# Per-tile loading of the complete expert weights (gate, up and down) with a narrower tile table, and DRAM-to-DRAM padding of the row lists

A Trainium2 kernel in raw Bass, reviewed for correctness before it was run.

## The reference

~~~python
import numpy as np
import jax
import jax.numpy as jnp
def _softmax(x, axis=-1):
    return jax.nn.softmax(x, axis=axis)
def _gelu(x):
    return jax.nn.gelu(x, approximate=True)
def _silu(x):
    return jax.nn.silu(x)
def _sigmoid(x):
    return jax.nn.sigmoid(x)
def _layernorm(x, axis=-1, eps=1e-05):
    m = jnp.mean(x, axis=axis, keepdims=True)
    v = jnp.var(x, axis=axis, keepdims=True)
    return (x - m) / jnp.sqrt(v + eps)
def _scatter_add(tgt, idx, src, axis=0):
    return tgt.at[idx].add(src)
def _segment_sum(src, seg, n):
    return jax.ops.segment_sum(src, seg, n)
kernel_name = 'mk_flamingo_gated_d1_seqx_r8_08fc00'
def setup_inputs(seed: int=0):
    np.random.seed(seed)
    _w = jnp.asarray
    def _rec_inputs():
        import jax
        import jax.numpy as jnp
        _rk = jax.random.key(seed)
        x = 7.22e-05 + 1 * jax.random.normal(jax.random.fold_in(_rk, 1), (64, 128, 128), jnp.float32)
        _lenS = 128 - jax.random.randint(jax.random.fold_in(_rk, 7), (64,), 0, max(1, 128 // 4) + 1, jnp.int32)
        _lenS2 = 77 - jax.random.randint(jax.random.fold_in(_rk, 8), (64,), 0, max(1, 77 // 4) + 1, jnp.int32)
        _ctx_768P = jax.random.normal(jax.random.fold_in(_rk, 11), (64, 16, 96), jnp.float32)
        _ctx_768c = jax.random.dirichlet(jax.random.fold_in(_rk, 511), 0.3 * jnp.ones((16,), jnp.float32), (64, 77))
        _ctx_768t = jnp.einsum('bsk,bkd->bsd', _ctx_768c, _ctx_768P)
        _ctx_768t = _ctx_768t * jax.lax.rsqrt(jnp.mean(jnp.square(_ctx_768t)) + 1e-12) * 0.953939
        ctx_768 = -0.000191848 + 0.999787 * (_ctx_768t + 0.3 * jax.random.normal(jax.random.fold_in(_rk, 611), (64, 77, 96), jnp.float32))
        _g = jax.random.normal(jax.random.fold_in(_rk, 9001), (2, 1), jnp.float32)
        _g = jnp.sign(_g) * jnp.maximum(jnp.abs(_g), 1.0) + (_g == 0) * 1.0
        g_xattn = _g[0]
        g_ffn = _g[1]
        return (x, ctx_768, g_xattn, g_ffn)
    x, ctx_768, g_xattn, g_ffn = _rec_inputs()
    def _L0_xattn_setup():
        import jax, jax.numpy as jnp
        import numpy as np
        NUM_HEADS = 16
        CLAMP = 10000.0
        key = jax.random.key(seed)
        ks = jax.random.split(key, 8)
        B, Nq, Nkv, Cq, Ckv = (4, 256, 256, 128, 96)
        s_q = 1.0 / np.sqrt(Cq)
        s_kv = 1.0 / np.sqrt(Ckv)
        return {'query': jax.random.normal(ks[0], (B, Nq, Cq), jnp.float32), 'key_value': jax.random.normal(ks[1], (B, Nkv, Ckv), jnp.float32), 'Wq': jax.random.normal(ks[2], (Cq, Cq), jnp.float32) * s_q, 'bq': jnp.zeros((Cq,), jnp.float32), 'Wk': jax.random.normal(ks[3], (Ckv, Cq), jnp.float32) * s_kv, 'bk': jnp.zeros((Cq,), jnp.float32), 'Wv': jax.random.normal(ks[4], (Ckv, Cq), jnp.float32) * s_kv, 'bv': jnp.zeros((Cq,), jnp.float32), 'Wo': jax.random.normal(ks[5], (Cq, Cq), jnp.float32) * s_q, 'bo': jnp.zeros((Cq,), jnp.float32)}
    _L0_xattn_all = _L0_xattn_setup()
    _L0_xattn_in = {k: v for k, v in _L0_xattn_all.items() if k in ('Wq', 'bq', 'Wk', 'bk', 'Wv', 'bv', 'Wo', 'bo')}
    del _L0_xattn_all
    def _L0_ffn_setup():
        import jax, jax.numpy as jnp
        import numpy as np
        TOPK = 4
        key = jax.random.key(seed)
        ks = jax.random.split(key, 9)
        B, T, D = (4, 256, 128)
        E, H = (32, 128)
        HS = H * TOPK
        s = lambda k, shape, fan: jax.random.normal(k, shape, dtype=jnp.float32) / np.sqrt(fan)
        return {'x': jax.random.normal(ks[0], (B, T, D), dtype=jnp.float32), 'router_w': s(ks[1], (E, D), D), 'router_bias': jnp.zeros((E,), dtype=jnp.float32), 'gate_w': s(ks[2], (E, H, D), D), 'up_w': s(ks[3], (E, H, D), D), 'down_w': s(ks[4], (E, D, H), H), 'sgate_w': s(ks[5], (HS, D), D), 'sup_w': s(ks[6], (HS, D), D), 'sdown_w': s(ks[7], (D, HS), HS)}
    _L0_ffn_all = _L0_ffn_setup()
    _L0_ffn_in = {k: v for k, v in _L0_ffn_all.items() if k in ('router_w', 'router_bias', 'gate_w', 'up_w', 'down_w', 'sgate_w', 'sup_w', 'sdown_w')}
    del _L0_ffn_all
    return {'x': x, 'ctx_768': ctx_768, 'g_xattn': g_xattn, 'g_ffn': g_ffn, 'L0_xattn_Wq': _L0_xattn_in['Wq'], 'L0_xattn_bq': _L0_xattn_in['bq'], 'L0_xattn_Wk': _L0_xattn_in['Wk'], 'L0_xattn_bk': _L0_xattn_in['bk'], 'L0_xattn_Wv': _L0_xattn_in['Wv'], 'L0_xattn_bv': _L0_xattn_in['bv'], 'L0_xattn_Wo': _L0_xattn_in['Wo'], 'L0_xattn_bo': _L0_xattn_in['bo'], 'L0_ffn_router_w': _L0_ffn_in['router_w'], 'L0_ffn_router_bias': _L0_ffn_in['router_bias'], 'L0_ffn_gate_w': _L0_ffn_in['gate_w'], 'L0_ffn_up_w': _L0_ffn_in['up_w'], 'L0_ffn_down_w': _L0_ffn_in['down_w'], 'L0_ffn_sgate_w': _L0_ffn_in['sgate_w'], 'L0_ffn_sup_w': _L0_ffn_in['sup_w'], 'L0_ffn_sdown_w': _L0_ffn_in['sdown_w']}
def reference(x, ctx_768, g_xattn, g_ffn, L0_xattn_Wq, L0_xattn_bq, L0_xattn_Wk, L0_xattn_bk, L0_xattn_Wv, L0_xattn_bv, L0_xattn_Wo, L0_xattn_bo, L0_ffn_router_w, L0_ffn_router_bias, L0_ffn_gate_w, L0_ffn_up_w, L0_ffn_down_w, L0_ffn_sgate_w, L0_ffn_sup_w, L0_ffn_sdown_w):
    import jax
    import jax.numpy as jnp
    def _L0_xattn_ref(query, key_value, Wq, bq, Wk, bk, Wv, bv, Wo, bo):
        import jax, jax.numpy as jnp
        import numpy as np
        NUM_HEADS = 16
        CLAMP = 10000.0
        B, Nq, Cq = query.shape
        Nkv = key_value.shape[1]
        H = NUM_HEADS
        D = Cq // H
        scale = D ** (-0.5)
        q = (query @ Wq + bq).reshape(B, Nq, H, D).transpose(0, 2, 1, 3)
        k = (key_value @ Wk + bk).reshape(B, Nkv, H, D).transpose(0, 2, 1, 3)
        v = (key_value @ Wv + bv).reshape(B, Nkv, H, D).transpose(0, 2, 1, 3)
        attn = jnp.einsum('bhqd,bhkd->bhqk', q, k) * scale
        attn = jnp.clip(attn, -CLAMP, CLAMP)
        attn = jax.nn.softmax(attn, axis=-1)
        attn = jnp.where(jnp.any(jnp.isnan(attn)), jnp.asarray(1.0 / Nkv, attn.dtype), attn)
        x = jnp.einsum('bhqk,bhkd->bqhd', attn, v).reshape(B, Nq, Cq)
        return x @ Wo + bo
    def _L0_ffn_ref(x, router_w, router_bias, gate_w, up_w, down_w, sgate_w, sup_w, sdown_w):
        import jax, jax.numpy as jnp
        import numpy as np
        TOPK = 4
        B, T, D = x.shape
        flat = x.reshape(B * T, D)
        logits = flat.astype(jnp.float32) @ router_w.T + router_bias
        scores = jax.nn.softmax(logits, axis=-1)
        topk_scores, topk_idx = jax.lax.top_k(scores, TOPK)
        topk_scores = topk_scores / jnp.clip(topk_scores.sum(axis=-1, keepdims=True), 1e-12, None)
        h = jax.nn.silu(jnp.einsum('nd,ehd->neh', flat, gate_w)) * jnp.einsum('nd,ehd->neh', flat, up_w)
        expert_out = jnp.einsum('neh,edh->ned', h, down_w)
        sel = jnp.take_along_axis(expert_out, topk_idx[:, :, None], axis=1)
        out = (sel * topk_scores.astype(flat.dtype)[:, :, None]).sum(axis=1)
        out = out + jax.nn.silu(flat @ sgate_w.T) * (flat @ sup_w.T) @ sdown_w.T
        return out.reshape(B, T, D)
    x = x + jnp.tanh(g_xattn[0]) * _L0_xattn_ref(_layernorm(x, axis=-1), ctx_768, L0_xattn_Wq, L0_xattn_bq, L0_xattn_Wk, L0_xattn_bk, L0_xattn_Wv, L0_xattn_bv, L0_xattn_Wo, L0_xattn_bo)
    x = x + jnp.tanh(g_ffn[0]) * _L0_ffn_ref(_layernorm(x, axis=-1), L0_ffn_router_w, L0_ffn_router_bias, L0_ffn_gate_w, L0_ffn_up_w, L0_ffn_down_w, L0_ffn_sgate_w, L0_ffn_sup_w, L0_ffn_sdown_w)
    return x
_drawn_inputs = setup_inputs
def setup_inputs(seed=0):
    import zlib
    import numpy as np
    out = dict(_drawn_inputs(seed))
    spreads = {'L0_xattn_bq': (0.0, 0.1),
     'L0_xattn_bk': (0.0, 0.1),
     'L0_xattn_bv': (0.0, 0.1),
     'L0_xattn_bo': (0.0, 0.1),
     'L0_ffn_router_bias': (0.0, 0.1)}
    factors = {}
    for name, (base, spread) in spreads.items():
        noise = np.random.default_rng([zlib.crc32(name.encode()), seed]).standard_normal(out[name].shape)
        drawn = base * np.exp(spread * noise) if base else spread * noise
        out[name] = jnp.asarray(drawn.astype(out[name].dtype))
    for name, factor in factors.items():
        out[name] = (out[name] * factor).astype(out[name].dtype)
    return out
~~~

## The kernel before

This version passed the check below.

Parts that the change does not touch are left out, as marked.

~~~python
from contextlib import ExitStack
import concourse.bass as bass
from concourse import mybir
F32 = mybir.dt.float32
BF16 = mybir.dt.bfloat16
U32 = mybir.dt.uint32
I32 = mybir.dt.int32
ALU = mybir.AluOpType
ACT = mybir.ActivationFunctionType
AX_X = mybir.AxisListType.X
B, T, D = 64, 128, 128
NKV, CKV = 77, 96
NH = 16
HD = D // NH
CLAMP = 10000.0
EPS = 1e-5
E, H = 32, 128
TOPK = 4
HS = 512
NS = HS // 128
TOKENS = B * T
CHUNKS = B // 4
EARLY = 1
MID = 10
ROW = D + 2
STRIDE = TOKENS + 128
DUMMY = E * STRIDE
XROWS = DUMMY + 128
TILES = 288
U3 = 18
X_PARTS = (2, 14, 16, 32)
TG = TILES // U3
EAT = 20
TW = EAT + U3 + 6
EHALF = 12
PER = 2
DEEP = 3
UNIT_AT = (1, 5, 9, 13)
PADS_SP = 16
NOWHERE = 1 << 20
C_ID, C_TRI, C_ONE, C_IOTA, C_EOFF, C_T, C_DEST, C_STEP, C_PADD, C_P, C_MASK, C_IND, C_TIND, C_END = (
    0, 128, 256, 384, 416, 448, 469, 473, 477, 478, 479, 483, 491, 499)
W_Q, W_O, W_R, W_SG, W_SU, W_SD, W_END = 0, 128, 256, 288, 800, 1312, 1824
V_RB, V_BO, V_BQ, V_GX, V_GF, V_END = 0, 32, 160, 161, 162, 163
GH = 4
NG = NH // GH
GK = GH * NKV
CH = GK // 128
TAIL = GK - 128 * CH
FILLS = NG * CH // 4 + 1
GC = GH * HD + GH
GS = 4 * GC
def build(nc, x, ctxT, wkv, wts, vecs, consts, gu, dn, out):
    x_rows = nc.dram_tensor("x_rows", (XROWS, ROW), F32).ap()
    y_rows = nc.dram_tensor("y_rows", (TOKENS * TOPK, D), F32).ap()
    tab_dram = nc.dram_tensor("tab_dram", (TG, TW), I32).ap()
    with ExitStack() as stack:
        def sb(name, shape, dt=F32):
            return stack.enter_context(nc.sbuf_tensor(name, shape, dt))
        def sem(name):
            return stack.enter_context(nc.semaphore(name))
        def sems(name, n=2):
            return [sem(f"{name}{i}") for i in range(n)]
        cst = sb("cst", [128, C_END])
        w = sb("w", [128, W_END])
        vec = sb("vec", [128, V_END])
        wkv_sb = sb("wkv_sb", [CKV + 1, 2 * D])
        moe = sb("moe", [128, 16 * TOPK * D])
        w_t = moe[:, 0:U3 * 2 * H].rearrange("p (u c) -> p u c", u=U3)
        w_dn = sb("w_dn", [128, E * D])
        x_all = sb("x_all", [128, B * D])
        x2T_all = sb("x2T_all", [128, TOKENS])
        x2T = sb("x2T", [128, T])
        tg = sb("tg", [128, 2])
        eps = sb("eps", [128, 1])
        bq_s = sb("bq_s", [128, 1])
        bias2 = sb("bias2", [128, D])
        tri = sb("tri", [128, 128], BF16)
        ones = sb("ones", [128, 128], BF16)
# ... lines 80 to 119 left out
        slot = sb("slot", [128, 2, TOPK], U32)
        dest = sb("dest", [128, 2, TOPK])
        cnt = sb("cnt", [128, E])
        cnti = sb("cnti", [128, E], I32)
        ntilei = sb("ntilei", [128, E], I32)
        ntile = sb("ntile", [128, E])
        ends = sb("ends", [128, E])
        starts = sb("starts", [128, E])
        adj = sb("adj", [128, E])
        past = sb("past", [128, U3 + 3, E])
        et = sb("et", [128, U3 + 3])
        valid = sb("valid", [128, U3])
        oht = sb("oht", [128, U3, E])
        srow = sb("srow", [128, U3])
        trow = sb("trow", [128, U3])
        row2 = sb("row2", [128, U3])
        tab = sb("tab", [128, TW], I32)
        basei = sb("basei", [1, E], I32)
        tab_sb = sb("tab_sb", [1, TG * TW], I32)
        pad = sb("pad", [128, 8, ROW])
        xin = sb("xin", [128, U3, ROW])
        xT = sb("xT", [128, 2, 128])
        sg = sb("sg", [128, DEEP, H])
        hT = sb("hT", [128, DEEP, 128])
        y_sb = sb("y_sb", [128, U3, D])
        ssg = sb("ssg", [128, 2, 512])
        hs = sb("hs", [128, 2, 512])
        yld = moe[:, :].rearrange("p (s q k d) -> p s q k d", s=4, q=4, k=TOPK)
        ps = stack.enter_context(nc.psum_tensor("ps", [128, 8, 512], F32))
# ... lines 149 to 161 left out
        S = {n: sem(n) for n in names.split()}
# ... lines 163 to 196 left out
        def tile_done(eng, places, n, u):
            need(eng, places[u % len(places)], n[u // len(places) + 3])
        def after(ins, places, n, u):
            count = n[u // len(places) + 3]
            return ins._wait_ge(places[u % len(places)], count)
        def bodies(body, fori):
            body(0, first=True)
# ... lines 204 to 206 left out
                body(3 * t + 3)
            with fori(TG - 3, TG - 1) as j:
                body(j, chunk=EARLY + MID + 1 - TG + j)
            body(TG - 1, last=True)
        def numbers(eng, numbers_sb, at, n, top):
            return nc.values_load_multi_w_load_instructions(
                numbers_sb[0:1, bass.ds(at, n)], engines=[eng.engine], min_val=0, max_val=top,
                skip_runtime_bounds_check_because="the table is computed within its bounds")[1]
        def padding(first):
            return x_rows[bass.ds(first, 128), :].rearrange("(p r) d -> p (r d)", r=8)
        block = stack.enter_context(nc.Block())
        @block.sync
        def _(sp):
            xv = x.rearrange("b t d -> t b d")
            def load_x(q):
                first, n = sum(X_PARTS[:q]), X_PARTS[q]
                sp.dma_start(x_all[:, first * D:(first + n) * D].rearrange("p (b d) -> p b d", d=D),
                             xv[:, first:first + n, :]).then_inc(s_x[q], 16)
            def load_ctx(m, u):
                sp.dma_start(ctx_sb[:, u, :], ctxT[:, bass.ds(m * NKV, NKV)]).then_inc(ctx_in[u], 16)
            load_x(0)
            sp.dma_start(vec[:, :], vecs).then_inc(s_vec, 16)
            sp.dma_start(cst[:, :], consts).then_inc(s_cst, 16)
            sp.dma_start(wkv_sb[:, :], wkv).then_inc(s_wkv, 16)
            load_ctx(0, 0)
            sp.dma_start(w[:, 0:W_SG], wts[:, 0:W_SG]).then_inc(s_w, 16)
            load_ctx(1, 1)
            load_x(1)
            sp.wait_ge(s_pad, 3)
            sp.dma_start(x_rows[DUMMY:DUMMY + 128, :], pad[:, 0, :]).then_inc(t_padded, 16)
            half = E * H
            later = {0: lambda: load_x(2),
                     1: lambda: load_x(3),
                     B - 4: lambda: sp.dma_start(w[:, W_SG:], wts[:, W_SG:]).then_inc(s_moe, 16),
                     B - 3: lambda: sp.dma_start(w_dn[:, :], dn).then_inc(s_moe, 16)}
            def step(i, u, has):
                if has(2) and not (isinstance(i, int) and i < 0):
                    need(sp, kv_p, i + 1)
                    load_ctx(i + 2, u)
                if isinstance(i, int) and i in later:
                    later[i]()
            pipeline(sp, step)
            sp.wait_ge(t_basei, 1)
            def paddings(e):
                for first in numbers(sp, basei, 4 * e, 4, XROWS - 128):
                    sp.dma_start(padding(first), pad[0:16, :, :].rearrange("p r d -> p (r d)")).then_inc(t_padded, 16)
            with sp.Fori(0, PADS_SP // 4) as e:
                paddings(e)
            sp.wait_ge(t_load, 16)
            sp.wait_ge(t_padded, 16 * (PADS_SP + 1))
            sp.wait_ge(t_padded2, 16 * (E - PADS_SP))
            for u in range(2):
                sp.wait_ge(sent[u], 64 * (B // 2))
            def load_tiles(j, begin=0, end=U3):
                firsts = numbers(sp, tab_sb, j * TW + begin, end - begin, XROWS - 128)
                es = numbers(sp, tab_sb, j * TW + EAT + begin, end - begin + 3, E - 1)
                for u in range(begin, end):
                    need(sp, y_sent[u], 16 * j)
                    sp.dma_start(w_t[:, u, :], gu[:, bass.ds(es[u - begin + 3] * (2 * H), 2 * H)]).then_inc(xin_in[u], 16)
                    sp.dma_start(xin[:, u, :], x_rows[bass.ds(firsts[u - begin], 128), :]).then_inc(xin_in[u], 16)
            load_tiles(0, 0, 4)
            load_tiles(0, 4, U3)
            with sp.Fori(1, TG) as j:
                load_tiles(j)
            for u in range(U3):
                sp.wait_ge(y_sent[u], 16 * TG)
            yv = y_rows.rearrange("(t p k) d -> p t (k d)", p=T, k=TOPK)
            outv = out.rearrange("b t d -> t b d")
            def load_y(c, v):
                if c >= 4:
                    sp.wait_ge(acc_d, c - 3)
# ... lines 278 to 287 left out
                store(c, c % 2)
                if c + 4 < CHUNKS:
                    load_y(c + 4, c % 4)
            for v in range(2):
                sp.wait_ge(out_sent[v], 16 * (CHUNKS // 2))
        @block.gpsimd
        def _(pool):
            pool.wait_ge(s_cst, 16)
            nc.gpsimd.tensor_copy(dest[:, 1, :], cst[:, C_DEST:C_DEST + TOPK]).then_inc(s_dest0, 1)
            nc.gpsimd.memset(pad[:, :, :], 0.0).then_inc(s_pad, 1)
            pool.wait_ge(s_pad, 1)
            nc.gpsimd.tensor_copy(pad[:, :, D:D + 1].rearrange("p r o -> p (r o)").bitcast(U32),
                                  cst[:, C_PADD:C_PADD + 1].broadcast_to([128, 8])).then_inc(s_pad, 2)
            pool.wait_ge(s_b2g, 1)
            pool.wait_ge(s_dest0, 1)
            def step(i, u, has):
                o = 1 - u
                if isinstance(i, int) and i in (-2, 0, 3):
                    for q in {-2: (0,), 0: (1,), 3: (2, 3)}[i]:
                        pool.wait_ge(s_x[q], 16)
                if has(0):
                    need_first(pool, xn_d, i + 1)
                    xi = x_all[:, bass.ds(i * D, D)]
                    nc.gpsimd.tensor_tensor(xi, xi, bias2[:, :], ALU.add).then_inc(xb_d, 1)
                if has(2):
                    m = i + 2
# ... lines 314 to 316 left out
                    nc.gpsimd.tensor_tensor(xc[:, :], x_all[:, bass.ds(m * D, D)],
                                            mv1[:, u, 0:1].broadcast_to([128, D]), ALU.subtract).then_inc(xc_d, 1)
                    need(pool, xc_d, m + 1)
                    nc.gpsimd.tensor_tensor(xn[:, u, :], xc[:, :], rs1[:, u:u + 1].broadcast_to([128, D]),
                                            ALU.mult).then_inc(xn_d, 1)
                if has(-3):
                    m, v = i - 3, o
                    need(pool, pos_d, m + 1)
                    nc.gpsimd.tensor_tensor(prod[:, :, :], onehot[:, :, :],
                                            pos[:, :].unsqueeze(1).broadcast_to([128, TOPK, E]),
                                            ALU.mult).then_inc(prod_d, 1)
                    need(pool, sent[v], upto(m, v, 64))
                    need_first(pool, dest_d, m)
# ... lines 330 to 332 left out
                    nc.gpsimd.tensor_tensor(dest[:, v, :], dest[:, 1 - v, :], cst[:, C_STEP:C_STEP + TOPK],
                                            ALU.add).then_inc(dest_d, 1)
                    need_first(pool, slot_d, m + 1)
                    for k in range(TOPK):
                        nc.gpsimd.indirect_dma_start(
                            x_rows, bass.IndirectOffsetOnAxis(ap=slot[:, v, k:k + 1], axis=0),
                            payload[:, v, k, :], None).then_inc(sent[v], 16)
            pipeline(pool, step)
            pool.wait_ge(t_tab, 2)
            pool.dma_start(tab_dram, tab[0:TG, :]).then_inc(t_store, 16)
            pool.wait_ge(t_store, 16)
            pool.dma_start(tab_sb[:, :], tab_dram.rearrange("(o n) k -> o (n k)", o=1)).then_inc(t_load, 16)
            def scatter(n, u):
                need_first(pool, y_d[u % PER], n[u // PER + 3])
                nc.gpsimd.indirect_dma_start(
                    y_rows, bass.IndirectOffsetOnAxis(ap=xin[:, u, D:D + 1].bitcast(U32), axis=0), y_sb[:, u, :], None,
                    bounds_check=TOKENS * TOPK - 1, oob_is_err=False).then_inc(y_sent[u], 16)
            with pool.Fori(0, TG) as j:
                n = counts(pool, j, U3 // PER)
# ... lines 352 to 354 left out
        def _(act):
# ... lines 356 to 362 left out
            def step(i, u, has):
# ... lines 364 to 434 left out
                if has(-2):
                    need(act, x2T_p, i - 1)
                    need(act, lg_p, i - 2)
                    nc.scalar.copy(x2T[:, :], ps_b[:, 0:T]).then_inc(x2T_d, 1)
                    nc.scalar.copy(x2T_all[:, bass.ds((i - 2) * T, T)], ps_b[:, 0:T]).then_inc(x2Ta_d, 1)
            pipeline(act, step)
            nc.scalar.preload_act_table(ACT.Silu)
            def ssilu(n, u):
                need(act, sg_p, 2 * n + 1)
                need(act, hs_d, n - 1)
                nc.scalar.activation(ssg[:, u % 2, :], bank[u % 2][:, :], ACT.Silu).then_inc(ssg_d, 1)
            act.wait_ge(t_basei, 1)
            for n in range(4 * EARLY):
                for first in numbers(act, basei, PADS_SP + 4 * n, 4, XROWS - 128):
                    act.dma_start(padding(first), pad[0:16, :, :].rearrange("p r d -> p (r d)")).then_inc(t_padded2, 16)
                ssilu(n, n % 4)
            def evac(n, u):
                tile_done(act, xT_p, n, u)
                nc.scalar.copy(xT[:, u % 2, :], ps_xT[:, 0:128]).then_inc(xT_d[u % PER], 1)
            def silu(n, u):
                tile_done(act, gu_p, n, u)
                nc.scalar.activation(sg[:, u % DEEP, :], ps_gu[u % 2][:, 0:H], ACT.Silu).then_inc(sg_d[u % PER], 1)
            def mixed_silu(c, k):
                unit = 4 * c + k
                need(act, sg_p, 2 * unit + 1)
                need(act, hs_d, unit - 1)
                nc.scalar.activation(ssg[:, k % 2, :], ps_g[:, :], ACT.Silu).then_inc(ssg_d, 1)
            def body(j, first=False, last=False, chunk=None):
                n = counts(act, j, U3 // PER + 1)
                for u in range(U3):
# ... lines 465 to 476 left out
        def _(dve):
# ... lines 478 to 481 left out
            dve.wait_ge(s_cst, 16)
            nc.vector.tensor_copy(tri[:, :], cst[:, C_TRI:C_TRI + 128]).then_inc(s_tri, 1)
            nc.vector.tensor_copy(ones[:, :], cst[:, C_ONE:C_ONE + 128]).then_inc(s_tri, 1)
            nc.vector.tensor_copy(base[:, 0, :], cst[:, C_EOFF:C_EOFF + E]).then_inc(s_base0, 1)
            dve.wait_ge(s_zero, 2)
            for n in range(2):
# ... lines 488 to 495 left out
            dve.wait_ge(s_tg, 1)
            nc.vector.tensor_scalar(bias2[:, :], vec[:, V_BO:V_BO + D], tg[:, 0:1], None, ALU.mult).then_inc(s_b2g, 1)
            dve.wait_ge(s_base0, 1)
            mask = cst[:, C_MASK:C_MASK + GH].unsqueeze(1).unsqueeze(3).broadcast_to([128, 2, GH, NKV])
            def step(i, u, has):
# ... lines 501 to 509 left out
                if has(2):
                    m = i + 2
                    nc.vector.bn_stats(st1[:, u, :], x_all[:, bass.ds(m * D, D)]).then_inc(st1_d, 1)
                if has(-2):
                    need(dve, rden_d, i - 1)
                    need(dve, oT_p, i - 2)
                    nc.vector.tensor_tensor(
                        o_sb[:, :].rearrange("p (g a d) -> p g a d", a=GH, d=HD),
                        ov[:, :, 0:GH * HD].rearrange("p g (a d) -> p g a d", a=GH),
                        rden[:, :].rearrange("p (g a) -> p g a", a=GH).unsqueeze(3).broadcast_to([128, NG, GH, HD]),
                        ALU.mult).then_inc(on_d, 1)
                if has(2):
                    need(dve, xn_d, i + 1)
# ... lines 523 to 558 left out
                if has(-3):
# ... lines 560 to 562 left out
                    nc.vector.tensor_tensor(onehot[:, :, :], iota.unsqueeze(1).broadcast_to([128, TOPK, E]),
                                            idxf[:, :].unsqueeze(2).broadcast_to([128, TOPK, E]),
                                            ALU.is_equal).then_inc(oh_d, 1)
                xi = x_all[:, bass.ds((i - 2) * D, D)] if has(-2) else None
                def difference(n):
# ... lines 568 to 573 left out
                if has(-2):
                    need(dve, y_p, i - 1)
                    need(dve, xb_d, i - 1)
                    nc.vector.scalar_tensor_tensor(out=xi, in0=ps_b[:, 0:D], scalar=tg[:, 0:1], in1=xi,
                                                   op0=ALU.mult, op1=ALU.add).then_inc(x1_d, 1)
                if has(0):
                    need(dve, mxc_d, i + 1)
# ... lines 581 to 585 left out
                if has(-3):
                    m, v = i - 3, o
                    need(dve, pre_p, m + 1)
                    need(dve, base_d, m)
                    nc.vector.tensor_tensor(pos[:, :], ps_b[:, 0:E], base[:, v, :], ALU.add).then_inc(pos_d, 1)
                    nc.vector.tensor_tensor(base[:, 1 - v, :], ps_b[:, E:2 * E], base[:, v, :],
                                            ALU.add).then_inc(base_d, 1)
                if has(-2):
                    need_first(dve, st2_d, i - 1)
# ... lines 595 to 600 left out
                if has(-2):
# ... lines 602 to 604 left out
                    nc.vector.tensor_scalar(payload[:, u, :, 0:D], xi.unsqueeze(1).broadcast_to([128, TOPK, D]),
                                            mv2[:, 0:1], rs2[:, :], ALU.subtract, ALU.mult).then_inc(x2_d, 1)
                if has(-3):
                    m, v = i - 3, o
# ... lines 609 to 611 left out
                    nc.vector.tensor_scalar(payload[:, v, :, D + 1:ROW].rearrange("p k o -> p (k o)"), e4[:, :], rse4[:, :], tg[:, 1:2],
                                            ALU.mult, ALU.mult).then_inc(gate_d, 1)
                    need(dve, slotf_d, m + 1)
                    nc.vector.tensor_copy(slot[:, v, :], slotf[:, :]).then_inc(slot_d, 1)
            pipeline(dve, step)
            def shared_hidden(n, u):
# ... lines 618 to 620 left out
                nc.vector.tensor_tensor(hs[:, u % 2, :], ssg[:, u % 2, :], bank[2 + u % 2][:, :],
                                        ALU.mult).then_inc(hs_d, 1)
            def take(c):
                for q in range(4):
                    xq = x_all[:, bass.ds((4 * c + q) * D, D)]
                    need(dve, sy_p, 16 * c + 12 + q + 1)
                    nc.vector.scalar_tensor_tensor(out=xq, in0=bank[4 + q][:, 0:D], scalar=tg[:, 1:2], in1=xq,
                                                   op0=ALU.mult, op1=ALU.add).then_inc(take_d, 1)
            steps = [0]
            def link(ins):
                steps[0] += 1
                ins.then_inc(t_step, 1)
# ... lines 633 to 637 left out
            link(nc.vector.tensor_scalar(cnti[:, :], cnt[:, :], 127.0, None, ALU.add))
            link(nc.vector.tensor_single_scalar(ntilei[:, :], cnti[:, :], 7, ALU.logical_shift_right))
            link(nc.vector.tensor_copy(ntile[:, :], ntilei[:, :]))
            link(nc.vector.tensor_tensor_scan(ends[:, :], cst[:, C_ONE:C_ONE + E], ntile[:, :], 0.0,
                                              ALU.mult, ALU.add))
            link(nc.vector.tensor_tensor(starts[:, :], ends[:, :], ntile[:, :], ALU.subtract))
            link(nc.vector.scalar_tensor_tensor(out=adj[:, :], in0=starts[:, :], scalar=-128.0,
                                                in1=cst[:, C_EOFF:C_EOFF + E], op0=ALU.mult, op1=ALU.add))
            link(nc.vector.memset(tab[:, U3:TW], 0))
            tnum = cst[:, C_T:C_T + U3 + 3]
            wide = [128, U3 + 3, E]
            link(nc.vector.tensor_tensor(past[:, :, :], tnum.unsqueeze(2).broadcast_to(wide),
                                         ends[:, :].unsqueeze(1).broadcast_to(wide), ALU.is_ge))
            link(nc.vector.reduce_sum(et[:, :], past[:, :, :], AX_X))
            nc.vector.tensor_scalar(tab[:, EAT:EAT + U3 + 3], et[:, :], float(E - 1), None, ALU.min).then_inc(t_tab, 1)
            shared_hidden(0, 0)
            half = [128, U3, E]
            link(nc.vector.tensor_scalar(valid[:, :], et[:, 3:], float(E), None, ALU.is_lt))
            link(nc.vector.tensor_tensor(oht[:, :, :], iota.unsqueeze(1).broadcast_to(half),
                                         et[:, 3:].unsqueeze(2).broadcast_to(half), ALU.is_equal))
            link(nc.vector.tensor_tensor(past[:, 0:U3, :], oht[:, :, :],
                                         adj[:, :].unsqueeze(1).broadcast_to(half), ALU.mult))
            link(nc.vector.reduce_sum(srow[:, :], past[:, 0:U3, :], AX_X))
            link(nc.vector.tensor_scalar(trow[:, :], tnum[:, 3:], 128.0, float(-DUMMY), ALU.mult, ALU.add))
            link(nc.vector.tensor_tensor(row2[:, :], trow[:, :], valid[:, :], ALU.mult))
            link(nc.vector.tensor_tensor(trow[:, :], row2[:, :], srow[:, :], ALU.add))
            nc.vector.tensor_scalar(tab[:, 0:U3], trow[:, :], float(DUMMY), None, ALU.add).then_inc(t_tab, 1)
            for n in range(1, 4 * EARLY):
                shared_hidden(n, n % 4)
                if n % 4 == 0:
                    take(n // 4 - 1)
            take(EARLY - 1)
            def hidden(n, u):
                tile_done(dve, sg_d, n, u)
                nc.vector.tensor_tensor(hT[:, u % DEEP, :], sg[:, u % DEEP, :], ps_gu[u % 2][:, H:2 * H],
                                        ALU.mult).then_inc(hT_d[u % PER], 1)
            def result(n, u):
                tile_done(dve, dn_p, n, u)
                nc.vector.tensor_scalar(y_sb[:, u % U3, :], ps_dn[u % 2][:, 0:D], xin[:, u % U3, D + 1:ROW], None,
                                        ALU.mult).then_inc(y_d[u % PER], 1)
            def mixed_hidden(c, k):
                unit = 4 * c + k
                need(dve, ssg_d, unit + 1)
                need(dve, sg_p, 2 * unit + 2)
                need(dve, sy_p, 4 * (unit - 1))
                nc.vector.tensor_tensor(hs[:, k % 2, :], ssg[:, k % 2, :], ps_u[:, :], ALU.mult).then_inc(hs_d, 1)
            def mixed_take(c):
                xs = x_all[:, bass.ds(c * 4 * D, 4 * D)]
                need(dve, sy_p, 16 * c + 16)
                nc.vector.scalar_tensor_tensor(out=xs, in0=ps_y[:, :], scalar=tg[:, 1:2], in1=xs,
                                               op0=ALU.mult, op1=ALU.add).then_inc(take_d, 4)
            def body(j, first=False, last=False, chunk=None):
                n = counts(dve, j, U3 // PER)
                for u in range(U3):
# ... lines 692 to 701 left out
            def combine(c):
# ... lines 703 to 705 left out
                two, one = yld[:, c % 4, :, 0:2, :], yld[:, c % 4, :, 0, :]
                nc.vector.tensor_tensor(two, two, yld[:, c % 4, :, 2:4, :], ALU.add).then_inc(half_d, 1)
                dve.wait_ge(half_d, 2 * c + 1)
                nc.vector.tensor_tensor(one, one, yld[:, c % 4, :, 1, :], ALU.add).then_inc(half_d, 1)
                dve.wait_ge(half_d, 2 * c + 2)
                nc.vector.tensor_tensor(xs, xs, one, ALU.add).then_inc(acc_d, 1)
            late = EARLY + MID
            ready = 0
# ... lines 714 to 724 left out
        def _(pe):
# ... lines 726 to 731 left out
            def step(i, u, has):
# ... lines 733 to 786 left out
                if has(-3):
                    need(pe, x2_d, i - 2)
                    need(pe, base_d, i - 3)
                    nc.tensor.transpose(ps_b[:, 0:T], payload[:, o, 0, 0:D], ident).then_inc(x2T_p, 1)
                keys_values()
                if has(-1):
                    turn(0)
                if has(-3):
                    need(pe, x2Ta_d, i - 2)
                    nc.tensor.matmul(ps_b[:, 0:E], x2T[:, :], w[:, W_R:W_R + E], start=True,
                                     stop=True).then_inc(lg_p, 1)
                if has(1):
                    need(pe, kv_d, i + 2)
                    need(pe, xn_d, i + 2)
                    nc.tensor.transpose(ps_f[:, 0:T], xn[:, o, :], ident).then_inc(xnT_p, 1)
                if has(-2):
                    need(pe, on_d, i - 1)
                    need(pe, lg_d, i - 2)
                    nc.tensor.transpose(ps_b[:, 0:T], o_sb[:, :], ident).then_inc(oT_p, 1)
                if has(-1):
                    turn(1)
                if has(1):
                    need(pe, xnT_d, i + 2)
                    nc.tensor.matmul(ps_f[:, 0:T], w[:, W_Q:W_Q + D], xnT[:, o, :], start=True,
                                     stop=True).then_inc(q_p, 1)
                if has(-2):
                    need(pe, oT_d, i - 1)
                    nc.tensor.matmul(ps_b[:, 0:D], oT[:, :], w[:, W_O:W_O + D], start=True, stop=True).then_inc(y_p, 1)
                if has(-1):
                    context(0)
# ... lines 817 to 841 left out
            def shared_up(c, n, u):
                need(pe, ssg_d, n - 1)
                need(pe, hs_d, n - 1)
                for which, (at, bk) in enumerate(((W_SG, u % 2), (W_SU, 2 + u % 2))):
                    nc.tensor.matmul(bank[bk][:, :], w[:, at + 128 * u:at + 128 * (u + 1)],
                                     x2T_all[:, bass.ds(c * 512, 512)], start=True, stop=True).then_inc(sg_p, 1)
            def shared_down(n, u):
                need(pe, hs_d, n + 1)
                for q in range(4):
                    if u == 0:
                        need(pe, take_d, n - 4 + q + 1)
                    nc.tensor.matmul(bank[4 + q][:, 0:D], hs[:, u % 2, q * 128:(q + 1) * 128],
                                     w[:, W_SD + 128 * u:W_SD + 128 * (u + 1)], start=u == 0,
                                     stop=u == NS - 1).then_inc(sy_p, 1)
            pe.wait_ge(s_moe, 32)
            pe.wait_ge(base_d, B)
            pe.wait_ge(x2Ta_d, B)
            shared_up(0, 0, 0)
            for n in range(1, 4 * EARLY):
                shared_up(n // 4, n, n % 4)
                shared_down(n - 1, (n - 1) % 4)
            shared_down(4 * EARLY - 1, 3)
            pe.wait_ge(take_d, 4 * EARLY)
            pe.wait_ge(t_load, 16)
            def turn_x(n16, n, u):
                if u > 0:
                    tile_done(pe, xT_d, n, u - 1)
                after(nc.tensor.transpose(ps_xT[:, 0:128], xin[:, u % U3, 0:D], ident),
                      xin_in, n16, u).then_inc(xT_p[u % PER], 1)
            def gate_up(n, u, first=False):
                if not (first and u < 2):
                    tile_done(pe, hT_d, n, u - 2)
                after(nc.tensor.matmul(ps_gu[u % 2][:, 0:H], w_t[:, u % U3, 0:H], xT[:, u % 2, :],
                                       start=True, stop=True), xT_d, n, u)
                nc.tensor.matmul(ps_gu[u % 2][:, H:2 * H], w_t[:, u % U3, H:2 * H], xT[:, u % 2, :],
                                 start=True, stop=True).then_inc(gu_p[u % PER], 1)
            def down(n, u, e):
                tile_done(pe, y_d, n, u - 2)
                after(nc.tensor.matmul(ps_dn[u % 2][:, 0:D], hT[:, u % DEEP, :], w_dn[:, bass.ds(e * D, D)], start=True,
                                       stop=True), hT_d, n, u).then_inc(dn_p[u % PER], 1)
            def units(c, k):
                unit = 4 * c + k
                return unit if isinstance(unit, int) else pe.to_reg(unit)
            def mixed_gate(c, k):
                unit = units(c, k)
                nc.tensor.matmul(ps_g[:, :], w[:, W_SG + 128 * k:W_SG + 128 * (k + 1)],
                                 x2T_all[:, bass.ds(c * 512, 512)], start=True,
                                 stop=True)._wait_ge(ssg_d, unit).then_inc(sg_p, 1)
            def mixed_up(c, k):
                unit = units(c, k)
                nc.tensor.matmul(ps_u[:, :], w[:, W_SU + 128 * k:W_SU + 128 * (k + 1)],
                                 x2T_all[:, bass.ds(c * 512, 512)], start=True,
                                 stop=True)._wait_ge(hs_d, unit).then_inc(sg_p, 1)
            def mixed_down(c, k):
                unit = 4 * c + k
                need(pe, hs_d, unit + 1)
                if k == 0:
                    need(pe, take_d, unit)
                for q in range(4):
                    nc.tensor.matmul(ps_y[:, q * D:(q + 1) * D], hs[:, k % 2, q * 128:(q + 1) * 128],
                                     w[:, W_SD + 128 * k:W_SD + 128 * (k + 1)], start=k == 0 and q == 0,
                                     stop=k == NS - 1 and q == 3).then_inc(sy_p, 1)
            def body(j, first=False, last=False, chunk=None):
                es = es0 if first else numbers(pe, tab_sb, j * TW + EAT, EHALF, E - 1)
                n, n16 = counts(pe, j, U3 // PER + 1), counts(pe, j, 2, dma=True)
                for u in range(U3):
                    if not (first and u < 3):
                        down(n, u - 3, es[u])
                    gate_up(n, u, first)
                    if chunk is not None and u in UNIT_AT:
                        mixed_gate(chunk, UNIT_AT.index(u))
                    if chunk is not None and u - 1 in UNIT_AT:
                        mixed_up(chunk, UNIT_AT.index(u - 1))
                    if not (last and u >= U3 - 2):
                        turn_x(n16, n, u + 2)
                    if chunk is not None and u - 3 in UNIT_AT:
                        mixed_down(chunk, UNIT_AT.index(u - 3))
                    if u == EHALF - 3:
                        es = es + numbers(pe, tab_sb, j * TW + EAT + EHALF, U3 + 3 - EHALF, E - 1)
                if last:
                    n = counts(pe, j, U3 // PER)
                    for u in range(U3 - 3, U3):
                        down(n, u, es[u + 3])
            es0 = numbers(pe, tab_sb, EAT, EHALF, E - 1)
            for u in range(2):
                turn_x(counts(pe, 0, 1, dma=True), counts(pe, 0, 1), u)
            bodies(body, pe.Fori)
            for u in range(PER):
                pe.wait_ge(y_d[u], TILES // PER)
            pe.wait_ge(take_d, 4 * (EARLY + MID))
            first = 4 * (EARLY + MID)
            shared_up(EARLY + MID, first, 0)
            for n in range(first + 1, B):
# ... lines 935 to 937 left out
def kernel(**inp):
# ... lines 939 to 944 left out
        return np.broadcast_to(v, (128, v.size))
    p = np.arange(128)
    f = np.float32
    consts = np.zeros((128, C_END), f)
    consts[:, C_ID:C_ID + 128] = np.eye(128, dtype=f)
    consts[:, C_TRI:C_TRI + 128] = (p[:, None] < p[None, :])
    consts[:, C_ONE:C_ONE + 128] = 1
    consts[:, C_IOTA:C_IOTA + E] = np.arange(E)
    consts[:, C_EOFF:C_EOFF + E] = np.arange(E) * STRIDE
    consts[:, C_T:C_T + U3 + 3] = U3 * p[:, None] + np.arange(-3, U3)
    consts[:, C_DEST:C_DEST + TOPK] = p[:, None] * TOPK + np.arange(TOPK)
    consts[:, C_STEP:C_STEP + TOPK] = T * TOPK
    consts[:, C_PADD] = NOWHERE
    consts[:, C_P] = p
    consts[:, C_MASK:C_MASK + GH] = (p[:, None] // HD % GH == np.arange(GH))
    row = p[:, None] + 128 * np.arange(CH)
    consts[:, C_IND:C_IND + CH * GH] = (row[:, :, None] // NKV == np.arange(GH)).reshape(128, -1)
    for m in range(2):
        head = (128 * CH + np.arange(TAIL)) // NKV
# ... lines 964 to 966 left out
                          arr("L0_ffn_sgate_w").T, arr("L0_ffn_sup_w").T, sd], axis=1)
    vecs = np.concatenate([rep(arr("L0_ffn_router_bias")), rep(arr("L0_xattn_bo")),
                           arr("L0_xattn_bq")[:, None], rep(arr("g_xattn")), rep(arr("g_ffn"))], axis=1)
    ctxT = np.ones((CKV + 1, B * NKV), f)
    ctxT[:CKV] = arr("ctx_768").transpose(2, 0, 1).reshape(CKV, B * NKV)
    wkv = np.concatenate([np.concatenate([arr("L0_xattn_W" + c), arr("L0_xattn_b" + c)[None, :]]) for c in "kv"],
                         axis=1)
    gu = np.concatenate([arr("L0_ffn_gate_w"), arr("L0_ffn_up_w")], axis=1).transpose(2, 0, 1).reshape(D, E * 2 * H)
    dn = arr("L0_ffn_down_w").transpose(2, 0, 1).reshape(H, E * D)
    ins = {
        "x": arr("x"),
        "ctxT": ctxT, "wkv": wkv,
        "wts": wts, "vecs": vecs, "consts": consts, "gu": gu, "dn": dn,
    }
    ins = {k: np.ascontiguousarray(v) for k, v in ins.items()}
    nc = bacc.Bacc("TRN2", target_bir_lowering=False, num_devices=1)
    aps = [nc.dram_tensor(f"in_{k}", v.shape, mybir.dt.from_np(v.dtype), kind="ExternalInput").ap()
           for k, v in ins.items()]
    out = nc.dram_tensor("out", (B, T, D), F32, kind="ExternalOutput").ap()
    build(nc, *aps, out)
    r = run(nc, [{f"in_{k}": v for k, v in ins.items()}], core_ids=[0])
    return r.results[0]["out"]
~~~

## The change

The resident 16 KiB-per-partition `w_dn` table goes away. Each tile slot of `w_t` now receives gate, up and down weights of its expert in one DMA from a packed `experts` input, so TensorE needs no expert numbers. The tile table drops its three look-back columns, and SP starts the first nine weight loads while padding and scatters are still finishing. Padding rows are copied from the dummy rows in `x_rows`, so the SBUF pad shrinks to one row per partition.

~~~diff
--- before.py
+++ after.py
@@ -30,10 +30,10 @@
 U3 = 18
 X_PARTS = (2, 14, 16, 32)
 TG = TILES // U3
 EAT = 20
-TW = EAT + U3 + 6
-EHALF = 12
+TW = EAT + U3 + 2
+EW = 2 * H + D
 PER = 2
 DEEP = 3
 UNIT_AT = (1, 5, 9, 13)
 PADS_SP = 16
@@ -49,9 +49,9 @@
 TAIL = GK - 128 * CH
 FILLS = NG * CH // 4 + 1
 GC = GH * HD + GH
 GS = 4 * GC
-def build(nc, x, ctxT, wkv, wts, vecs, consts, gu, dn, out):
+def build(nc, x, ctxT, wkv, wts, vecs, consts, experts, out):
     x_rows = nc.dram_tensor("x_rows", (XROWS, ROW), F32).ap()
     y_rows = nc.dram_tensor("y_rows", (TOKENS * TOPK, D), F32).ap()
     tab_dram = nc.dram_tensor("tab_dram", (TG, TW), I32).ap()
     with ExitStack() as stack:
@@ -65,10 +65,9 @@
         w = sb("w", [128, W_END])
         vec = sb("vec", [128, V_END])
         wkv_sb = sb("wkv_sb", [CKV + 1, 2 * D])
         moe = sb("moe", [128, 16 * TOPK * D])
-        w_t = moe[:, 0:U3 * 2 * H].rearrange("p (u c) -> p u c", u=U3)
-        w_dn = sb("w_dn", [128, E * D])
+        w_t = moe[:, 0:U3 * EW].rearrange("p (u c) -> p u c", u=U3)
         x_all = sb("x_all", [128, B * D])
         x2T_all = sb("x2T_all", [128, TOKENS])
         x2T = sb("x2T", [128, T])
         tg = sb("tg", [128, 2])
@@ -125,19 +124,19 @@
         ntile = sb("ntile", [128, E])
         ends = sb("ends", [128, E])
         starts = sb("starts", [128, E])
         adj = sb("adj", [128, E])
-        past = sb("past", [128, U3 + 3, E])
-        et = sb("et", [128, U3 + 3])
+        past = sb("past", [128, U3, E])
+        et = sb("et", [128, U3])
         valid = sb("valid", [128, U3])
         oht = sb("oht", [128, U3, E])
         srow = sb("srow", [128, U3])
         trow = sb("trow", [128, U3])
         row2 = sb("row2", [128, U3])
         tab = sb("tab", [128, TW], I32)
         basei = sb("basei", [1, E], I32)
         tab_sb = sb("tab_sb", [1, TG * TW], I32)
-        pad = sb("pad", [128, 8, ROW])
+        pad = sb("pad", [128, ROW])
         xin = sb("xin", [128, U3, ROW])
         xT = sb("xT", [128, 2, 128])
         sg = sb("sg", [128, DEEP, H])
         hT = sb("hT", [128, DEEP, 128])
@@ -212,9 +211,10 @@
             return nc.values_load_multi_w_load_instructions(
                 numbers_sb[0:1, bass.ds(at, n)], engines=[eng.engine], min_val=0, max_val=top,
                 skip_runtime_bounds_check_because="the table is computed within its bounds")[1]
         def padding(first):
-            return x_rows[bass.ds(first, 128), :].rearrange("(p r) d -> p (r d)", r=8)
+            return (x_rows[bass.ds(first, 128), :].rearrange("(p r) d -> p (r d)", r=8),
+                    x_rows[DUMMY:DUMMY + 128, :].rearrange("(p r) d -> p (r d)", r=8))
         block = stack.enter_context(nc.Block())
         @block.sync
         def _(sp):
             xv = x.rearrange("b t d -> t b d")
@@ -232,41 +232,52 @@
             sp.dma_start(w[:, 0:W_SG], wts[:, 0:W_SG]).then_inc(s_w, 16)
             load_ctx(1, 1)
             load_x(1)
             sp.wait_ge(s_pad, 3)
-            sp.dma_start(x_rows[DUMMY:DUMMY + 128, :], pad[:, 0, :]).then_inc(t_padded, 16)
+            sp.dma_start(x_rows[DUMMY:DUMMY + 128, :], pad[:, :]).then_inc(t_padded, 16)
             half = E * H
             later = {0: lambda: load_x(2),
                      1: lambda: load_x(3),
-                     B - 4: lambda: sp.dma_start(w[:, W_SG:], wts[:, W_SG:]).then_inc(s_moe, 16),
-                     B - 3: lambda: sp.dma_start(w_dn[:, :], dn).then_inc(s_moe, 16)}
+                     B - 4: lambda: sp.dma_start(w[:, W_SG:], wts[:, W_SG:]).then_inc(s_moe, 16)}
             def step(i, u, has):
                 if has(2) and not (isinstance(i, int) and i < 0):
                     need(sp, kv_p, i + 1)
                     load_ctx(i + 2, u)
                 if isinstance(i, int) and i in later:
                     later[i]()
             pipeline(sp, step)
             sp.wait_ge(t_basei, 1)
+            sp.wait_ge(t_padded, 16)
             def paddings(e):
                 for first in numbers(sp, basei, 4 * e, 4, XROWS - 128):
-                    sp.dma_start(padding(first), pad[0:16, :, :].rearrange("p r d -> p (r d)")).then_inc(t_padded, 16)
+                    sp.dma_start(*padding(first)).then_inc(t_padded, 16)
             with sp.Fori(0, PADS_SP // 4) as e:
                 paddings(e)
             sp.wait_ge(t_load, 16)
+            def load_weights(e, u):
+                sp.dma_start(w_t[:, u, :], experts[:, bass.ds(e * EW, EW)]).then_inc(xin_in[u], 16)
+            def load_rows(first, u):
+                sp.dma_start(xin[:, u, :], x_rows[bass.ds(first, 128), :]).then_inc(xin_in[u], 16)
+            def load_tiles(j):
+                firsts = numbers(sp, tab_sb, j * TW, U3, XROWS - 128)
+                es = numbers(sp, tab_sb, j * TW + EAT, U3, E - 1)
+                for u in range(U3):
+                    need(sp, y_sent[u], 16 * j)
+                    load_weights(es[u], u)
+                    load_rows(firsts[u], u)
+            es = numbers(sp, tab_sb, EAT, U3, E - 1)
+            for u in range(U3 // 2):
+                load_weights(es[u], u)
             sp.wait_ge(t_padded, 16 * (PADS_SP + 1))
             sp.wait_ge(t_padded2, 16 * (E - PADS_SP))
             for u in range(2):
                 sp.wait_ge(sent[u], 64 * (B // 2))
-            def load_tiles(j, begin=0, end=U3):
-                firsts = numbers(sp, tab_sb, j * TW + begin, end - begin, XROWS - 128)
-                es = numbers(sp, tab_sb, j * TW + EAT + begin, end - begin + 3, E - 1)
-                for u in range(begin, end):
-                    need(sp, y_sent[u], 16 * j)
-                    sp.dma_start(w_t[:, u, :], gu[:, bass.ds(es[u - begin + 3] * (2 * H), 2 * H)]).then_inc(xin_in[u], 16)
-                    sp.dma_start(xin[:, u, :], x_rows[bass.ds(firsts[u - begin], 128), :]).then_inc(xin_in[u], 16)
-            load_tiles(0, 0, 4)
-            load_tiles(0, 4, U3)
+            firsts = numbers(sp, tab_sb, 0, U3, XROWS - 128)
+            for u in range(U3 // 2):
+                load_rows(firsts[u], u)
+            for u in range(U3 // 2, U3):
+                load_weights(es[u], u)
+                load_rows(firsts[u], u)
             with sp.Fori(1, TG) as j:
                 load_tiles(j)
             for u in range(U3):
                 sp.wait_ge(y_sent[u], 16 * TG)
@@ -293,12 +304,11 @@
         @block.gpsimd
         def _(pool):
             pool.wait_ge(s_cst, 16)
             nc.gpsimd.tensor_copy(dest[:, 1, :], cst[:, C_DEST:C_DEST + TOPK]).then_inc(s_dest0, 1)
-            nc.gpsimd.memset(pad[:, :, :], 0.0).then_inc(s_pad, 1)
+            nc.gpsimd.memset(pad[:, :], 0.0).then_inc(s_pad, 1)
             pool.wait_ge(s_pad, 1)
-            nc.gpsimd.tensor_copy(pad[:, :, D:D + 1].rearrange("p r o -> p (r o)").bitcast(U32),
-                                  cst[:, C_PADD:C_PADD + 1].broadcast_to([128, 8])).then_inc(s_pad, 2)
+            nc.gpsimd.tensor_copy(pad[:, D:D + 1].bitcast(U32), cst[:, C_PADD:C_PADD + 1]).then_inc(s_pad, 2)
             pool.wait_ge(s_b2g, 1)
             pool.wait_ge(s_dest0, 1)
             def step(i, u, has):
                 o = 1 - u
@@ -443,11 +453,12 @@
                 need(act, sg_p, 2 * n + 1)
                 need(act, hs_d, n - 1)
                 nc.scalar.activation(ssg[:, u % 2, :], bank[u % 2][:, :], ACT.Silu).then_inc(ssg_d, 1)
             act.wait_ge(t_basei, 1)
+            act.wait_ge(t_padded, 16)
             for n in range(4 * EARLY):
                 for first in numbers(act, basei, PADS_SP + 4 * n, 4, XROWS - 128):
-                    act.dma_start(padding(first), pad[0:16, :, :].rearrange("p r d -> p (r d)")).then_inc(t_padded2, 16)
+                    act.dma_start(*padding(first)).then_inc(t_padded2, 16)
                 ssilu(n, n % 4)
             def evac(n, u):
                 tile_done(act, xT_p, n, u)
                 nc.scalar.copy(xT[:, u % 2, :], ps_xT[:, 0:128]).then_inc(xT_d[u % PER], 1)
@@ -643,23 +654,23 @@
             link(nc.vector.tensor_tensor(starts[:, :], ends[:, :], ntile[:, :], ALU.subtract))
             link(nc.vector.scalar_tensor_tensor(out=adj[:, :], in0=starts[:, :], scalar=-128.0,
                                                 in1=cst[:, C_EOFF:C_EOFF + E], op0=ALU.mult, op1=ALU.add))
             link(nc.vector.memset(tab[:, U3:TW], 0))
-            tnum = cst[:, C_T:C_T + U3 + 3]
-            wide = [128, U3 + 3, E]
+            tnum = cst[:, C_T:C_T + U3]
+            wide = [128, U3, E]
             link(nc.vector.tensor_tensor(past[:, :, :], tnum.unsqueeze(2).broadcast_to(wide),
                                          ends[:, :].unsqueeze(1).broadcast_to(wide), ALU.is_ge))
             link(nc.vector.reduce_sum(et[:, :], past[:, :, :], AX_X))
-            nc.vector.tensor_scalar(tab[:, EAT:EAT + U3 + 3], et[:, :], float(E - 1), None, ALU.min).then_inc(t_tab, 1)
+            nc.vector.tensor_scalar(tab[:, EAT:EAT + U3], et[:, :], float(E - 1), None, ALU.min).then_inc(t_tab, 1)
             shared_hidden(0, 0)
             half = [128, U3, E]
-            link(nc.vector.tensor_scalar(valid[:, :], et[:, 3:], float(E), None, ALU.is_lt))
+            link(nc.vector.tensor_scalar(valid[:, :], et[:, :], float(E), None, ALU.is_lt))
             link(nc.vector.tensor_tensor(oht[:, :, :], iota.unsqueeze(1).broadcast_to(half),
-                                         et[:, 3:].unsqueeze(2).broadcast_to(half), ALU.is_equal))
+                                         et[:, :].unsqueeze(2).broadcast_to(half), ALU.is_equal))
             link(nc.vector.tensor_tensor(past[:, 0:U3, :], oht[:, :, :],
                                          adj[:, :].unsqueeze(1).broadcast_to(half), ALU.mult))
             link(nc.vector.reduce_sum(srow[:, :], past[:, 0:U3, :], AX_X))
-            link(nc.vector.tensor_scalar(trow[:, :], tnum[:, 3:], 128.0, float(-DUMMY), ALU.mult, ALU.add))
+            link(nc.vector.tensor_scalar(trow[:, :], tnum, 128.0, float(-DUMMY), ALU.mult, ALU.add))
             link(nc.vector.tensor_tensor(row2[:, :], trow[:, :], valid[:, :], ALU.mult))
             link(nc.vector.tensor_tensor(trow[:, :], row2[:, :], srow[:, :], ALU.add))
             nc.vector.tensor_scalar(tab[:, 0:U3], trow[:, :], float(DUMMY), None, ALU.add).then_inc(t_tab, 1)
             for n in range(1, 4 * EARLY):
@@ -852,18 +863,17 @@
                         need(pe, take_d, n - 4 + q + 1)
                     nc.tensor.matmul(bank[4 + q][:, 0:D], hs[:, u % 2, q * 128:(q + 1) * 128],
                                      w[:, W_SD + 128 * u:W_SD + 128 * (u + 1)], start=u == 0,
                                      stop=u == NS - 1).then_inc(sy_p, 1)
-            pe.wait_ge(s_moe, 32)
+            pe.wait_ge(s_moe, 16)
             pe.wait_ge(base_d, B)
             pe.wait_ge(x2Ta_d, B)
             shared_up(0, 0, 0)
             for n in range(1, 4 * EARLY):
                 shared_up(n // 4, n, n % 4)
                 shared_down(n - 1, (n - 1) % 4)
             shared_down(4 * EARLY - 1, 3)
             pe.wait_ge(take_d, 4 * EARLY)
-            pe.wait_ge(t_load, 16)
             def turn_x(n16, n, u):
                 if u > 0:
                     tile_done(pe, xT_d, n, u - 1)
                 after(nc.tensor.transpose(ps_xT[:, 0:128], xin[:, u % U3, 0:D], ident),
@@ -874,11 +884,11 @@
                 after(nc.tensor.matmul(ps_gu[u % 2][:, 0:H], w_t[:, u % U3, 0:H], xT[:, u % 2, :],
                                        start=True, stop=True), xT_d, n, u)
                 nc.tensor.matmul(ps_gu[u % 2][:, H:2 * H], w_t[:, u % U3, H:2 * H], xT[:, u % 2, :],
                                  start=True, stop=True).then_inc(gu_p[u % PER], 1)
-            def down(n, u, e):
+            def down(n, u):
                 tile_done(pe, y_d, n, u - 2)
-                after(nc.tensor.matmul(ps_dn[u % 2][:, 0:D], hT[:, u % DEEP, :], w_dn[:, bass.ds(e * D, D)], start=True,
+                after(nc.tensor.matmul(ps_dn[u % 2][:, 0:D], hT[:, u % DEEP, :], w_t[:, u % U3, 2 * H:EW], start=True,
                                        stop=True), hT_d, n, u).then_inc(dn_p[u % PER], 1)
             def units(c, k):
                 unit = 4 * c + k
                 return unit if isinstance(unit, int) else pe.to_reg(unit)
@@ -901,13 +911,12 @@
                     nc.tensor.matmul(ps_y[:, q * D:(q + 1) * D], hs[:, k % 2, q * 128:(q + 1) * 128],
                                      w[:, W_SD + 128 * k:W_SD + 128 * (k + 1)], start=k == 0 and q == 0,
                                      stop=k == NS - 1 and q == 3).then_inc(sy_p, 1)
             def body(j, first=False, last=False, chunk=None):
-                es = es0 if first else numbers(pe, tab_sb, j * TW + EAT, EHALF, E - 1)
                 n, n16 = counts(pe, j, U3 // PER + 1), counts(pe, j, 2, dma=True)
                 for u in range(U3):
                     if not (first and u < 3):
-                        down(n, u - 3, es[u])
+                        down(n, u - 3)
                     gate_up(n, u, first)
                     if chunk is not None and u in UNIT_AT:
                         mixed_gate(chunk, UNIT_AT.index(u))
                     if chunk is not None and u - 1 in UNIT_AT:
@@ -915,15 +924,12 @@
                     if not (last and u >= U3 - 2):
                         turn_x(n16, n, u + 2)
                     if chunk is not None and u - 3 in UNIT_AT:
                         mixed_down(chunk, UNIT_AT.index(u - 3))
-                    if u == EHALF - 3:
-                        es = es + numbers(pe, tab_sb, j * TW + EAT + EHALF, U3 + 3 - EHALF, E - 1)
                 if last:
                     n = counts(pe, j, U3 // PER)
                     for u in range(U3 - 3, U3):
-                        down(n, u, es[u + 3])
-            es0 = numbers(pe, tab_sb, EAT, EHALF, E - 1)
+                        down(n, u)
             for u in range(2):
                 turn_x(counts(pe, 0, 1, dma=True), counts(pe, 0, 1), u)
             bodies(body, pe.Fori)
             for u in range(PER):
@@ -950,9 +956,9 @@
     consts[:, C_TRI:C_TRI + 128] = (p[:, None] < p[None, :])
     consts[:, C_ONE:C_ONE + 128] = 1
     consts[:, C_IOTA:C_IOTA + E] = np.arange(E)
     consts[:, C_EOFF:C_EOFF + E] = np.arange(E) * STRIDE
-    consts[:, C_T:C_T + U3 + 3] = U3 * p[:, None] + np.arange(-3, U3)
+    consts[:, C_T:C_T + U3] = U3 * p[:, None] + np.arange(U3)
     consts[:, C_DEST:C_DEST + TOPK] = p[:, None] * TOPK + np.arange(TOPK)
     consts[:, C_STEP:C_STEP + TOPK] = T * TOPK
     consts[:, C_PADD] = NOWHERE
     consts[:, C_P] = p
@@ -972,12 +978,13 @@
     wkv = np.concatenate([np.concatenate([arr("L0_xattn_W" + c), arr("L0_xattn_b" + c)[None, :]]) for c in "kv"],
                          axis=1)
     gu = np.concatenate([arr("L0_ffn_gate_w"), arr("L0_ffn_up_w")], axis=1).transpose(2, 0, 1).reshape(D, E * 2 * H)
     dn = arr("L0_ffn_down_w").transpose(2, 0, 1).reshape(H, E * D)
+    experts = np.concatenate([gu.reshape(D, E, 2 * H), dn.reshape(H, E, D)], axis=2).reshape(D, E * EW)
     ins = {
         "x": arr("x"),
         "ctxT": ctxT, "wkv": wkv,
-        "wts": wts, "vecs": vecs, "consts": consts, "gu": gu, "dn": dn,
+        "wts": wts, "vecs": vecs, "consts": consts, "experts": experts,
     }
     ins = {k: np.ascontiguousarray(v) for k, v in ins.items()}
     nc = bacc.Bacc("TRN2", target_bir_lowering=False, num_devices=1)
     aps = [nc.dram_tensor(f"in_{k}", v.shape, mybir.dt.from_np(v.dtype), kind="ExternalInput").ap()
~~~

## The check

The check is the build for the chip, then a run in the instruction-level simulator with its race detector on. The run must end, and the outputs must be finite and agree with the reference within bounds. The ways it can end:

A. it passes
B. a data race: two accesses to the same memory (SBUF, PSUM or DRAM) that nothing orders, a PSUM bank conflict among them
C. a semaphore race: a wait that different increments can meet, or an increment or clear that is not ordered with a wait and can change what the wait sees
D. deadlock or hang: instructions wait on each other for ever, whether the build finds the cycle, the simulator stops, or the run times out
E. NaN or inf turns up in an output or on the way
F. wrong values: finite, but they differ from the reference by more than the check allows
G. a read of memory that was never written or still holds another tile's data, or an access out of bounds
H. the build refuses the kernel: no space, an operand or instruction that the hardware rules do not allow, or a check of the builder such as low-precision accumulation
I. the chip stops the program with an error

## The review, before the run

**Reuse of `w_t` slots (highest risk).** The down weights now live in a slot that is reloaded every trip, and `down` runs three tiles late, for slots 15 to 17 in the next body. The reload of slot u waits on `need(sp, y_sent[u], 16 * j)`. That count comes from the scatter of tile (j-1, u), which waits on `y_d`, which follows `dn_p` from that tile's `down`. So the last read of `w_t[:, u % U3, 2 * H:EW]` precedes the overwrite. For u-3 = -3, `u % U3` is 15 and `u % DEEP` is 0, which is also 15 % 3, so weights and `hT` belong to the same tile.

**Arrival of the down weights.** `xin_in[u]` gets 16 + 16 per trip, as before. `turn_x` waits for both, and `down` follows through `xT_d`, `gu_p` and `hT_d`. In the first trip, slots 0 to 8 get weights early and rows later, but the total is still 32. Slots 9 to 17 get both after the padding waits. The next increments to a slot come only after `y_sent`, so no count is met by the wrong DMA.

**`moe` aliasing.** `U3 * EW` = 18·384 = 6912 of 8192 columns. `yld` covers all 8192, but its loads follow the `y_sent[u]` ≥ 16·TG waits. The early loads of slots 0 to 8 follow `t_load`, so the table is built and the attention pipeline has ended on DVE.

**Dropped `pe.wait_ge(t_load, 16)`.** PE no longer reads `tab_sb`. Its first tile transpose waits on `xin_in`, whose DMAs SP issues after `t_load`, so the old ordering still holds transitively. `take_d` still guards the PSUM banks.

**Padding copies (least trusted place).** Source and destination are both in `x_rows`. The dummy rows are written from `pad` under `s_pad` ≥ 3. SP and ACT each take `wait_ge(t_padded, 16)` before copying. SP issues no further `t_padded` increments before its own wait, so only the dummy DMA can satisfy ACT's wait.

The largest destination is 31·8320 + 8192 + 128 = 266240 = `DUMMY`, so no copy touches its source. Scatters land below each expert's count, and padding starts at the count. The remaining doubt is a detector that treats an indirect write as covering the whole tensor. The previous version already had unordered padding writes beside those scatters and passed. Final counts still match: 16·17 on `t_padded` and 16·16 on `t_padded2`.

**Table.** TW = 40: rows in 0..17, experts in 20..37, and the rest cleared by the linked memset. The largest index is 15·40 + 38 = 638 of 640. `C_T` holds 18·p + u in 18 columns. `et`, `past` and `valid` all drop the offset of 3 consistently. `past` is overwritten only after its linked reduction.

**Layout.** `gu` is (D, E, 2H) and `dn` is (H, E, D), joined on axis 2 with D = H = 128. Slice `e * EW` therefore gives gate, up, down. `hT` (H × tokens) as stationary operand against (H × D) gives tokens × D. The input order matches the `build` signature.

**Other counts.** `s_moe` now has one DMA, and PE waits for 16. SP's loop loads 36 numbers where it loaded 39, and PE loads none, so register pressure falls. SBUF use falls by `w_dn` and seven of the eight pad rows.

**Deadlock.** The early weights need only `t_load`. ACT's paddings interleave with `ssilu`, whose PE partners need `s_moe`, `base_d` and `x2Ta_d`. None of these waits on SP's tile loads.

**Numerics and initialisation.** The expert math stays fp32 with the same products. `pad` is fully cleared before its index column is written, so the copied dummy rows are defined.

Chances: A 87%, B 5%, C 1%, D 2%, E 0.5%, F 2%, G 1%, H 1%, I 0.5%.

Forecast: A

## The result

The version passed the check. It also gave the right result on a Trainium2 chip.

## Which parts matter

Each of these was run through the same check:

- the change without its part at lines 250 to 449 (from `def paddings(e):`) of the kernel before: was refused by the build ("IndexError: too many indices for AP: access pattern is 2-dimensional, but 3 were indexed /   line 981, in kernel: build(nc, *aps, out) /   line 218, in build: @block.sync")
- the change without its part at lines 647 to 856 (from `tnum = cst[:, C_T:C_T + U3 + 3]`) of the kernel before: was refused by the build ("AssertionError: tensor_tensor free size mismatch: AP[0] has 576 elements per partition, AP[1] has 672 elements per partition /   line 993, in kernel: build(nc, *aps, out) /   line 487, in build: @block.vector")

## Why

The run passed the check and was also right on a Trainium2 chip. What follows is traced from the printed code.

**Slots of `w_t`.** SP overwrites slot u after `need(sp, y_sent[u], 16 * j)`. The last reader is now `down`, through `w_t[:, u % U3, 2 * H:EW]`, three tiles behind `gate_up`. The chain is `down`, then `dn_p`, then `result`, then `y_d`, then the scatter, then `y_sent`. For slots 15 to 17, `down` runs at u = 0 to 2 of the next body, and their reload still waits for that scatter. Releasing a `w_t` slot once `gate_up` was done would have been enough for the weights of the old layout and a race in this one; the slot of `xin` is read until the scatter in both.

**Arrival of a tile.** Each trip adds 16 for the weights and 16 for the rows to `xin_in[u]`, 32 in all. In the first trip, slots 0 to 8 get the 16 for the weights early and the 16 for the rows later. The change leaves the counts that `turn_x` waits for as they were, and the kernel before also added 32 per trip; `counts` is not shown, but if they ask for the full 32, as the review assumed, the weights alone cannot meet the wait. A wait for 16 could have been met by the weights while the rows were missing. `down` needs no wait of its own on the load, because it follows `turn_x` through `xT_d`, `gu_p` and `hT_d`.

**Padding.** The copies read the dummy rows of `x_rows`, written by one DMA that adds 16 to `t_padded`. SP and ACT both wait for 16 before copying. SP adds more only after its own wait, so ACT's wait cannot be met by a later copy. Those waits order each copy after the write of the rows that it reads. The totals are 16·17 on `t_padded` and 16·16 on `t_padded2`, as waited for. If a base is the expert's offset plus its count, the highest destination ends at 31·8320 + 8192 + 128 = 266240, which is `DUMMY`, so source and destination do not meet.

**Table.** The values at `C_T` now start at 18·p instead of 18·p - 3, `et` and `past` drop the three look-back columns, and `valid`, `oht` and `trow` read from column 0 instead of column 3. Dropping the shift in only some of these, with widths that still matched, could have moved tiles to other experts or rows. A full mismatch of widths is caught earlier: the change without its table part was refused because 576 elements met 672, that is 18·32 against 21·32.

**Single counts.** `s_moe` now gets one DMA, and PE waits for 16. A wait left at 32 would never end (not run alone). The omitted table part reaches the `s_moe` line, but the build stopped first, so that run says nothing about it.

**Dropped wait.** PE no longer reads `tab_sb`, so `pe.wait_ge(t_load, 16)` has nothing left to protect. SP issues the tile loads only after its own `t_load` wait.

**What is not settled.** Both runs with a part left out were refused by the build: one for the table widths, one because `pad` is now two-dimensional and was still indexed with three. They show that those parts belong together with the new shapes. They do not test any wait, slot or count. `counts`, `need`, `bodies` and the code that fills `basei` are left out or only partly shown, so their exact numbers rest on the pass.

## On a chip

The chip gave the right result, so nothing about the values is left open for the run made; other inputs and the speed gained or lost are not shown. The Trainium skill's page "DMA: Bandwidth & Descriptors" says that two DMAs are not ordered by sharing a queue or engine; the padding copies have their `t_padded` waits on the chip too.

## The review in hindsight

The forecast of A was right. The step that decided it was following the slot release to its new last reader: `y_sent[u]` comes after `down`, even for slots 15 to 17 that finish in the next body. It then named the padding copies as the least trusted place and closed them with the single DMA that can bring `t_padded` to 16, and with the bound 266240 against `DUMMY`. It kept a doubt about how the detector treats indirect writes; the check reported no race.

There is a small slip of wording: "The largest index is 15·40 + 38 = 638 of 640" gives the end of the range, and the last element read is 637. The statement that scatters land below each expert's count rests on lines that are left out, as does the base of the padding. Neither changes the conclusion.

## What to carry to other kernels

When data joins a buffer slot that is recycled, find its new last reader and check that the slot's release comes after that reader, including the tiles that finish in the next trip. When two DMAs add to one semaphore, are now issued at different times, and one reader needs the data of both, check that the reader waits for the sum; the Trainium skill's page "DMA: Bandwidth & Descriptors" says that only the full count means the data has landed. When a copy's source moves from SBUF to DRAM, check for each issuing engine that its copy is ordered after the completion of the DMA that wrote that source.
